# A change to a kernel

A Trainium2 kernel in Tile. Each change is traced through the code before it is run; then its result is given, and at the end why.

## The inputs

The reference program's inputs, by name, type and shape:

~~~text
L0_attn_a_x: float32 [4, 1024, 256]
L0_attn_a_W_q: float32 [256, 256]
L0_attn_a_W_k: float32 [256, 256]
L0_attn_a_W_v: float32 [256, 256]
L0_attn_a_W_o: float32 [256, 256]
L0_attn_a_W_down_kv: float32 [256, 64]
L0_attn_a_W_up_k: float32 [64, 256]
L0_attn_a_W_up_v: float32 [64, 256]
L0_attn_b_Wq: float32 [256, 256]
L0_attn_b_Wv: float32 [256, 256]
L0_attn_b_Wg: float32 [256, 256]
L0_attn_b_Wo: float32 [256, 256]
L0_attn_b_beta: float32 [16]
L0_attn_b_ln_gamma: float32 [256]
L0_attn_b_ln_beta: float32 [256]
L0_ffn_gate_w: float32 [256, 8]
L0_ffn_w1: float32 [8, 256, 1024]
L0_ffn_w2: float32 [8, 1024, 256]
L1_attn_a_qkv_w: float32 [768, 256]
L1_attn_a_out_w: float32 [256, 256]
L1_attn_b_Wi: float32 [256, 256]
L1_attn_b_Wf: float32 [256, 256]
L1_attn_b_Wg: float32 [256, 256]
L1_attn_b_conv_i: float32 [256, 4]
L1_attn_b_conv_f: float32 [256, 4]
L1_attn_b_g_norm_weight: float32 [256]
L1_attn_b_Wo: float32 [256, 256]
L1_ffn_U1: float32 [256, 64]
L1_ffn_V1: float32 [64, 1024]
L1_ffn_b1: float32 [1024]
L1_ffn_U2: float32 [1024, 64]
L1_ffn_V2: float32 [64, 256]
L1_ffn_b2: float32 [256]
~~~

## The kernel

This version passes the check below. Parts that the changes do not touch are left out, as marked.

~~~python
from contextlib import ExitStack
import numpy as np
import concourse.bass as bass
import concourse.tile as tile
from concourse import mybir
from concourse._compat import with_exitstack
F32 = mybir.dt.float32
F32R = mybir.dt.float32r
BF16 = mybir.dt.bfloat16
U32 = mybir.dt.uint32
AF = mybir.ActivationFunctionType
ALU = mybir.AluOpType
AX = mybir.AxisListType
PSUM = bass.MemoryType.PSUM
B, S, D = 4, 1024, 256
NT = B * S
TT = S // 128
H, HD = 16, 16
CH = 512
NE, CAP, HID = 8, 256, 1024
DL = 64
FF, RANK = 1024, 64
LAMBDA = 0.01
EPS = 1e-5
# ... lines 25 to 30 stand in the diff
        nc = self.nc
        self.const = ctx.enter_context(tc.tile_pool(name="const", bufs=1))
        self.dram = ctx.enter_context(tc.tile_pool(name="dram", bufs=2, space=bass.MemoryType.DRAM))
        self.ident = self.const.tile([128, 128], F32, name="ident")
        nc.sync.dma_start(self.ident, t["ident"])
        self.power = self.const.tile([128, TT], F32, name="power")
# ... lines 37 to 42 stand in the diff
                self.to = {
                    (b, c): self.dram.tile([CH, D], F32, name=f"x{b}{c}") for b in range(B) for c in range(2)
                }
            else:
                self.to = self.halves_of(self.out)
            getattr(self, phase)()
            self.res = self.to
    def halves_of(self, x):
        return {(b, c): x[(2 * b + c) * CH : (2 * b + c + 1) * CH, :] for b in range(B) for c in range(2)}
    def pool(self, ctx, name, bufs, **kw):
        return ctx.enter_context(self.tc.tile_pool(name=name, bufs=bufs, reuse_waits="tile", **kw))
    def load(self, pool, name, shape, pattern=None, tag=None, **sizes):
        tl = pool.tile(shape, F32, name=f"{name}_sb", tag=tag or name)
        src = self.t[name]
        if pattern:
            src = src.rearrange(pattern, **sizes)
        self.nc.sync.dma_start(tl, src)
        return tl
    def split(self, pool, src, name):
        nc = self.nc
        hi = pool.tile(list(src.shape), F32R, name=f"{name}_hi")
        lo = pool.tile(list(src.shape), F32R, name=f"{name}_lo")
        nc.vector.tensor_copy(hi, src)
        nc.vector.tensor_tensor(lo, src, hi.bitcast(F32), ALU.subtract)
# ... lines 67 to 84 left out
    def stats(self, work, src):
        nc = self.nc
        n = src.shape[1]
        mv = work.tile([128, n, 2], F32, name="mv")
        for i in range(n):
            st = work.tile([128, 6], F32, name="st", bufs=4)
            nc.vector.bn_stats(st, src[:, i, :])
            nc.vector.bn_aggr(mv[:, i, :], st)
        return mv
    def inv_std(self, work, var, eps):
        nc = self.nc
        n = var.shape[1]
        ve = work.tile([128, TT], F32, name="ve")
        rs = work.tile([128, TT], F32, name="rs")
        nc.vector.tensor_scalar(ve[:, :n], var, eps, None, ALU.add)
        nc.gpsimd.tensor_tensor(rs[:, :n], ve[:, :n], self.power[:, :n], ALU.pow)
        return rs
    def residual(self, b, c, work, name="xr", bufs=None):
        x = work.tile([128, 4, D], F32, name=name, bufs=bufs)
        self.nc.sync.dma_start(x, self.res[b, c].rearrange("(n p) d -> p n d", p=128))
        return x
    def norm_tok(self, b, c, work):
        nc = self.nc
        xs = self.residual(b, c, work, "xi")
# ... lines 109 to 115 stand in the diff
    def flip(self, src, ps):
        for k in range(2):
            pt = ps()
            for i in range(4):
                self.nc.tensor.transpose(
                    pt[:, i * 128 : (i + 1) * 128], src[:, i, k * 128 : (k + 1) * 128], self.ident
                )
            yield k, pt
    def flip_parts(self, src, work, ps):
        nc = self.nc
        xh = work.tile([128, 2, CH], F32R, name="ch", bufs=self.cbufs)
        xl = work.tile([128, 2, CH], F32R, name="cl", bufs=self.cbufs)
        for k, pt in self.flip(src, ps):
            nc.scalar.copy(xh[:, k, :], pt)
            nc.vector.tensor_tensor(xl[:, k, :], pt, xh[:, k, :].bitcast(F32), ALU.subtract)
        return xh, xl
    def norm(self, b, c, work, ps):
        return self.flip_parts(self.norm_tok(b, c, work), work, ps)
    def add_out(self, b, c, work, mm, ps, bias=None):
        nc = self.nc
        xr = self.residual(b, c, work)
        if bias is not None:
            nc.gpsimd.tensor_tensor(xr, xr, bias.unsqueeze(1).to_broadcast([128, 4, D]), ALU.add)
        for i in range(0, 4, 2):
            po = ps()
            for j in range(2):
                mm(po[:, j * D : (j + 1) * D], slice((i + j) * 128, (i + j + 1) * 128))
            xs = xr[:, i : i + 2, :]
            nc.vector.tensor_tensor(xs, xs, po.rearrange("p (j d) -> p j d", j=2), ALU.add)
        nc.sync.dma_start(self.to[b, c].rearrange("(n p) d -> p n d", p=128), xr)
    def weave(self, main, side, share=1.0):
        done = 0
        for i, step in enumerate(main):
            step()
# ... lines 150 to 155 left out
    def spread(self, line, steps, start, end=None):
        for i, step in enumerate(steps):
            at = start if end is None else start + (end - start) * (i + 0.5) / len(steps)
            line.append((at, len(line), step))
    def play(self, line):
        for _, _, step in sorted(line, key=lambda e: e[:2]):
            step()
    def by_rows(self, head, tail):
        for step in head(0):
            step()
        for b in range(B):
            self.weave(tail(b), head(b + 1) if b + 1 < B else [])
    def retention(self):
        nc = self.nc
        with ExitStack() as ctx:
# ... lines 171 to 174 left out
            bank = lambda: pt.tile([128, CH], F32, name="bank")
# ... lines 176 to 180 left out
            nc.vector.tensor_scalar(lam, lam, 0.5, 0.5, ALU.mult, ALU.add)
            half = p1.tile([128, 2, 2], F32, name="half")
            nc.vector.tensor_scalar(half, vec[:, :, 1:3], 0.5, None, ALU.mult)
            of = {}
            def recur(b, o):
                st = of[b]["st"] = p2.tile([128, S], F32, name="state")
                pv = self.pair(pp, wv, o, of[b]["x"])
                nc.vector.tensor_tensor_scan(st, lam[:, o : o + 1].to_broadcast([128, S]), pv, 0.0, ALU.mult, ALU.add)
            def read(b, o):
                pq = self.pair(pp, wq, o, of[b]["x"])
                nc.vector.tensor_tensor(of[b]["y"][:, o, :], pq, of[b]["st"], ALU.mult)
            def head(b):
                return self.gated_head(b, of, p2, bank, [recur, read, lambda b, o: self.gate(of[b], o, pp, wg, p2)])
            def scale(b, c):
# ... lines 195 to 197 left out
                for i in range(4):
                    nc.gpsimd.tensor_scalar(
                        yt[:, i, :], yt[:, i, :], mv[:, i, 0:1], rs[:, i : i + 1], ALU.subtract, ALU.mult
# ... lines 201 to 206 left out
        ps = pp.tile([128, 2, CH], F32, name="pj")
# ... lines 208 to 215 left out
    def gated_head(self, b, of, work, bank, parts):
# ... lines 217 to 220 left out
        steps = [start, lambda: normed(0), lambda: normed(1)]
# ... lines 222 to 260 left out
            bank = lambda: pt.tile([128, CH], F32, name="bank")
# ... lines 262 to 315 left out
            bank = lambda: pt.tile([128, CH], F32, name="bank")
# ... lines 317 to 362 left out
    def moe(self):
        nc, tc = self.nc, self.tc
        with ExitStack() as ctx:
# ... lines 366 to 369 left out
            pd = self.dram
            pt = self.pool(ctx, "moe_pt", 7, space=PSUM)
            bank = lambda: pt.tile([128, CH], F32, name="bank")
# ... lines 373 to 379 left out
            for pair in range(B // 2):
                vals = p2.tile([128, TT, 2 * NE, 5], BF16, name="vals")
                nc.vector.tensor_copy(vals[:, :, :, 0:2], place.unsqueeze(2).to_broadcast([128, TT, 2 * NE, 2]))
                rows = [pd.tile([S, D], F32, name=f"rows{i}") for i in range(2)]
# ... lines 384 to 403 left out
    def route(self, pair, m, gate, vals, rows, p1, p2, pt, bank):
        nc = self.nc
        R = 2 * NE
# ... lines 407 to 433 left out
        pr = p2.tile([128, TT, R], F32, name="pr")
# ... lines 435 to 456 left out
            nc.tensor.matmul(pc, lhsT=m["before"], rhs=flat(mask), start=True, stop=False)
# ... lines 458 to 481 left out
        nc.vector.tensor_tensor(slot, rank(sel), sel, ALU.mult)
        pc = bank()[:, : R * 2 * 5].rearrange("p (r h v) -> p r h v", r=R, h=2)
        for r in range(R):
            hot = p2.tile([128, TT, CAP], BF16, name="hot", tag="hot")
            for t in range(TT):
                nc.vector.tensor_scalar(hot[:, t, :], m["iota"], slot[:, t, r : r + 1], None, ALU.is_equal)
            for h in range(2):
                for t in range(TT):
                    nc.tensor.matmul(
# ... lines 491 to 494 left out
                        stop=t == TT - 1,
# ... lines 496 to 499 left out
        nc.vector.tensor_tensor(idx, lists[:, :, :, 0], lists[:, :, :, 1], ALU.add)
        gates = p2.tile([128, R, 2], F32, name="gates")
        nc.vector.tensor_tensor(gates, lists[:, :, :, 2], lists[:, :, :, 3], ALU.add)
        nc.vector.tensor_tensor(gates, gates, lists[:, :, :, 4], ALU.add)
        return idx, gates
    def expert(self, e, rows, acc, idx, gates, p1, p2, bank):
# ... lines 506 to 508 left out
        for name, k in (("w1", 2), ("w2", NF)):
            parts = [p2.tile([128, k, HID * D // 128 // k], F32R, name=f"{name}{p}") for p in "hl"]
            src = t[name][e].rearrange("(k p) f -> p k f", p=128)
            for q in range(2):
                ks = slice(q * k // 2, (q + 1) * k // 2)
                raw = p2.tile([128, k // 2, HID * D // 128 // k], F32, name="raw", tag="raw")
                nc.sync.dma_start(raw, src[:, ks, :])
                nc.scalar.copy(parts[0][:, ks, :], raw)
                nc.gpsimd.tensor_tensor(parts[1][:, ks, :], raw, parts[0][:, ks, :].bitcast(F32), ALU.subtract)
            w.append(parts)
        w1, w2 = w
        xg = p2.tile([128, 4, D], F32, name="xg")
        for j in range(4):
            nc.gpsimd.indirect_dma_start(
                out=xg[:, j, :],
                out_offset=None,
                in_=rows[j // 2][:, :],
                in_offset=bass.IndirectOffsetOnAxis(ap=idx[:, j // 2 * NE + e, j % 2 : j % 2 + 1], axis=0),
            )
        x = self.flip_parts(xg, p2, bank)
        hh = p2.tile([128, NF, CH], F32R, name="hh", bufs=1)
        hl = p2.tile([128, NF, CH], F32R, name="hl", bufs=1)
        for f in range(NF):
            ps = bank()
            self.project(ps, w1, slice(f * 128, (f + 1) * 128), x)
            h = p2.tile([128, CH], F32, name="h", tag="h", bufs=3)
# ... lines 535 to 537 left out
        for i in range(2):
# ... lines 539 to 552 left out
            for h in range(2):
                y = p2.tile([128, D], F32, name="yg", bufs=4)
                g = gates[:, i * NE + e, h : h + 1]
                nc.scalar.activation(y, ps[:, h * D : (h + 1) * D], AF.Copy, scale=g)
                nc.gpsimd.indirect_dma_start(
# ... lines 558 to 561 left out
                    compute_op=ALU.add,
                )
    def attention_decay(self):
        nc, tc = self.nc, self.tc
        with ExitStack() as ctx:
            p1 = self.pool(ctx, "at1", 1)
            pd = self.dram
            pm = self.pool(ctx, "at_pm", 2, space=PSUM)
            ps3 = self.pool(ctx, "at_ps", 3, space=PSUM)
            pav = self.pool(ctx, "at_av", 1, space=PSUM)
            pair_ps = lambda: pm.tile([128, 2 * CH], F32, name="mxp")
# ... lines 573 to 579 stand in the diff
                wuv = self.split(p1, self.load(p2, "a_wuv", [128, D], tag="stage"), "wuv")
                wkvd = self.latent_weight(p1, p2, bank)
            fall = self.load(p1, "fall", [128, S])
            grow = self.load(p1, "grow", [128, S])
            diag = self.load(p1, "diag", [128, 2, 128])
            p2 = self.pool(ctx, "at2", 2)
            of = {}
            self.cbufs = 2
# ... lines 588 to 594 stand in the diff
                v = p2.tile([128, CH], F32, name="v", tag="v")
                if scale == 1.0:
                    nc.vector.tensor_tensor(v, ps, table[:, at], ALU.mult)
                else:
                    nc.vector.scalar_tensor_tensor(v, ps, scale, table[:, at], ALU.mult, ALU.mult)
                hi = p2.tile([128, CH], F32R, name="vh")
                lo = p2.tile([128, CH], F32R, name="vl")
                nc.scalar.copy(hi, v)
                nc.gpsimd.tensor_tensor(lo, v, hi.bitcast(F32), ALU.subtract)
                for p, src in (("h", hi), ("l", lo)):
                    nc.sync.dma_start(of[b]["d"][name + p][o * 128 : (o + 1) * 128, at], src.bitcast(F32))
            def normed(b, c):
                of[b]["x", c] = self.norm(b, c, p2, bank)
            def queries(b, c, o):
                ps = bank()
                self.project(ps, wq, slice(o * 128, (o + 1) * 128), of[b]["x", c])
                keep(b, "qf", o, c, ps, fall, 1.0 / 16)
                keep(b, "qb", o, c, ps, grow, 1.0 / 16)
            def latent(b, c):
                ps = bank()
                self.project(ps, wkvd, slice(0, 128), of[b]["x", c])
                of[b]["lat", c] = self.stack(ps, p2, "lat")
            def keys(b, c, o):
                ps = bank()
                self.by_stack(ps, [(w[r, o * 128 : (o + 1) * 128], of[b]["lat", c][r, :]) for w, r in self.halves(wuk)])
                keep(b, "kf", o, c, ps, grow, 1.0)
                keep(b, "kb", o, c, ps, fall, 1.0)
            def values(b, c, i):
                ps = bank()
                for j in range(2):
                    ts = slice((2 * i + j) * 128, (2 * i + j + 1) * 128)
# ... lines 626 to 628 left out
                kt = 4 * c + 2 * i
                nc.scalar.copy(self.value_cols(b, kt), ps.rearrange("p (k h d) -> p k h d", k=2, h=H))
            def prepare(b):
                steps = [lambda: start(b)]
                later = []
                for c in range(2):
                    steps.append(lambda c=c: normed(b, c))
                    steps.append(lambda c=c: latent(b, c))
                    for o in range(2):
                        to = steps if o == 0 else later
                        to.append(lambda c=c, o=o: keys(b, c, o))
                        to.append(lambda c=c, o=o: queries(b, c, o))
# ... lines 641 to 658 stand in the diff
                else:
# ... lines 660 to 688 stand in the diff
                if i < 0:
                    self.strips(ps, [(CH, *f, q0)])
                elif i > 3:
# ... lines 692 to 762 stand in the diff
    def value_cols(self, b, kt):
        va = self.va[b % 2][:, kt : kt + 2, : H * 17]
# ... lines 765 to 793 stand in the diff
            if rest and width:
                todo.append((width, lo, *rest))
            lo += width
        for width, lo, w, x, at in sorted(todo, key=lambda a: a[0]):
            if width == 128:
                to = ps[:, min(lo, CH - 256) : min(lo, CH - 256) + 256] if lo + 256 > CH else ps[:, lo : lo + 256]
                rhs = x[:, at : at + 128].unsqueeze(1).to_broadcast([64, 2, 128])
                self.nc.tensor.matmul(to.rearrange("p (a b) -> p a b", a=2), lhsT=w, rhs=rhs, start=True, stop=True)
            else:
                self.nc.tensor.matmul(
                    ps[:, lo : lo + width], lhsT=w, rhs=x[:, at : at + width], start=True, stop=True
                )
    def stack(self, ps, work, name):
        nc = self.nc
        st = work.tile([128, CH], F32R, name=name)
        nc.scalar.copy(st, ps)
        nc.vector.tensor_tensor(st[64:, :], ps[64:, :], st[64:, :].bitcast(F32), ALU.subtract)
        return st
    def halves(self, w):
        return ((w[0], slice(0, 128)), (w[1], slice(0, 64)))
    def by_stack(self, out, parts):
        for n, (w, x) in enumerate(parts):
            self.nc.tensor.matmul(out, lhsT=w, rhs=x, start=n == 0, stop=n == len(parts) - 1)
    def latent_weight(self, p1, p2, bank):
# ... lines 818 to 821 left out
        nc.vector.tensor_tensor(ws, ws, wv, ALU.add)
        ps = bank()
        for o in range(2):
            for k in range(2):
                nc.tensor.matmul(
                    ps[:, o * 128 : (o + 1) * 128],
                    lhsT=ws[:, k, o * 128 : (o + 1) * 128],
                    rhs=wd[:, k, :],
                    start=k == 0,
                    stop=k == 1,
                )
# ... lines 833 to 854 stand in the diff
            p1 = self.pool(ctx, "wn1", 1)
            ps3 = self.pool(ctx, "wn_ps", 3, space=PSUM)
            pt3 = self.pool(ctx, "wn_pt", 3, space=PSUM)
            pav = self.pool(ctx, "wn_av", 2, space=PSUM)
            bank = lambda: ps3.tile([128, CH], F32, name="sc")
            tbank = lambda: pt3.tile([128, CH], F32, name="pt")
            self.cbufs = 2
            with ExitStack() as setup:
                p2 = self.pool(setup, "wn_set", 2)
                raw = self.load(p2, "r_wq", [128, 2, D], "(k p) n -> p k n", tag="stage", p=128)
                nc.vector.tensor_scalar(raw, raw, -(HD**-0.5), None, ALU.mult)
                wq = self.split(p1, raw, "r_wq")
                wk, wv, wo = (self.weight(p1, p2, f"r_{n}", D) for n in ("wk", "wv", "wo"))
            cos = self.load(p1, "cos", [128, S])
            sin = self.load(p1, "sin", [128, S])
# ... lines 870 to 874 left out
            T = [{n: p1.tile([128, 2, S], F32R, name=f"T{n}{i}") for n in "qk"} for i in range(2)]
            va = [p1.tile([128, TT, H * 17 + 15], F32, name=f"va{i}") for i in range(2)]
            vg = [p1.tile([16, H, 32], F32, name=f"vg{i}") for i in range(2)]
            for i in range(2):
                for n in "qk":
                    nc.gpsimd.memset(T[i][n].bitcast(F32), 0.0)
# ... lines 881 to 883 left out
            def start(b):
                of[b] = {
                    "d": {n + p: self.dram.tile([D, S], F32, name=f"r{n}{p}") for n in "qk" for p in "hl"},
                    "on": p2.tile([128, TT, D], F32, name="on"),
                    "sg": p2.tile([128, TT, H, 4], F32, name="sg"),
                    "ng": p2.tile([128, TT, H], F32, name="ng"),
                }
                nc.gpsimd.memset(of[b]["sg"][:, :2], BIG)
            def turned(b, c, o, n, w):
                at = slice(c * CH, (c + 1) * CH)
                ps = bank()
                self.project(ps, w, slice(o * 128, (o + 1) * 128), of[b]["x"])
                v = p2.tile([128, CH], F32, name="v")
                sh = p2.tile([128, CH], F32, name="sh")
                nc.vector.tensor_tensor(v, ps, cos[:, at], ALU.mult)
                nc.vector.stream_shuffle(sh, ps, [i ^ 1 for i in range(32)])
                nc.gpsimd.tensor_tensor(sh, sh, sin[:, at], ALU.mult)
                nc.gpsimd.tensor_tensor(v, v, sh, ALU.add)
                hi = p2.tile([128, CH], F32R, name=f"{n}h", bufs=3)
                lo = p2.tile([128, CH], F32R, name=f"{n}l", bufs=3)
                nc.scalar.copy(hi, v)
                nc.gpsimd.tensor_tensor(lo, v, hi.bitcast(F32), ALU.subtract)
                of[b][n, o] = hi, lo
                for p, src in (("h", hi), ("l", lo)):
                    nc.sync.dma_start(of[b]["d"][n + p][o * 128 : (o + 1) * 128, at], src.bitcast(F32))
                if n == "k" and c == 0:
                    of[b]["kg", o] = kg = [p2.tile([128, H, 4], F32R, name=f"kg{o}{p}") for p in "hl"]
                    for to, src in zip(kg, (hi, lo)):
                        nc.vector.tensor_tensor(
                            to,
                            src[:, :4].bitcast(F32).unsqueeze(1).to_broadcast([128, H, 4]),
                            of_head[:, o, :].unsqueeze(2).to_broadcast([128, H, 4]),
                            ALU.mult,
                        )
            def first_keys(b, c):
# ... lines 919 to 926 left out
                sb = p2.tile([64, CH], F32, name="sgc", bufs=1)
                nc.scalar.copy(sb, ps[:64, :])
                ps = bank()
                for i in range(4):
                    nc.tensor.transpose(ps[:, i * 64 : (i + 1) * 64], sb[:, i * 128 : (i + 1) * 128], self.ident[:64, :64])
                f = 2 if c == 0 else 0
                sg = of[b]["sg"][:, 4 * c : 4 * c + 4]
                nc.scalar.copy(sg[:, f:], ps[:, f * 64 : 256].rearrange("p (t h k) -> p t h k", h=H, k=4))
                nc.vector.tensor_reduce(of[b]["ng"][:, 4 * c : 4 * c + 4, :], sg, AX.X, ALU.min)
            def values(b, c, i):
                ps = bank()
                for j in range(2):
                    self.project_tok(
                        ps[:, j * D : (j + 1) * D], of[b]["x"], slice((2 * i + j) * 128, (2 * i + j + 1) * 128), wv
                    )
                kt = 4 * c + 2 * i
                to = va[b % 2][:, kt : kt + 2, : H * 17].rearrange("p k (h d) -> p k h d", d=17)[:, :, :, :HD]
                nc.scalar.copy(to, ps.rearrange("p (k h d) -> p k h d", k=2, h=H))
# ... lines 945 to 955 left out
            def prepare(b):
                steps = [lambda: start(b)]
                for c in range(2):
                    steps.append(lambda c=c: normed(b, c))
                    for n, w in (("k", wk), ("q", wq)):
                        for o in range(2):
                            steps.append(lambda c=c, o=o, n=n, w=w: turned(b, c, o, n, w))
                    steps.append(lambda c=c: first_keys(b, c))
                    for i in range(2):
                        steps.append(lambda c=c, i=i: values(b, c, i))
                return [*steps, lambda: first_values(b)]
            def fetch(b, g, n):
                for name in "qk":
                    for i, part in enumerate("hhl" if name == "q" else "hlh"):
                        src = of[b]["d"][name + part][64 * g : 64 * g + 64, :].rearrange("(p r) t -> r p t", p=2)
                        nc.sync.dma_start(T[n % 2][name][i:128:4, :, :].bitcast(F32), src)
            def scores(b, g, n, qt):
                k0 = max(qt - 1, 0) * 128
                width = 128 if qt == 0 else 256
                mask = masks[:, 0:1, :] if qt == 0 else masks[:, 1:3, :] if qt == 1 else masks[:, 3:5, :]
                mask = mask.rearrange("p a t -> p (a t)")
                if qt % 4 == 0:
                    of[b, g] = {"nm": p2.tile([128, 4, 4], F32, name="nm")}
                nm = of[b, g]["nm"]
                pr = of[b, g][qt] = p2.tile([128, 4, 256], F32, name="pr", bufs=3)
                for i in range(2):
                    ps = bank()
                    r = slice(64 * i, 64 * i + 64)
                    for p in range(2):
                        nc.tensor.matmul(
                            ps[:, p * 256 : (p + 1) * 256],
                            lhsT=T[n % 2]["q"][r, p, qt * 128 : (qt + 1) * 128],
                            rhs=T[n % 2]["k"][r, p, k0 : k0 + 256],
# ... lines 989 to 991 left out
                    for p in range(2):
                        j = 2 * p + i
                        low = nm[:, qt % 4, j : j + 1]
                        ts = p2.tile([128, 256], F32, name="ts", bufs=4)
                        nc.vector.tensor_tensor_reduce(
                            out=ts[:, :width], in0=ps[:, p * 256 : p * 256 + width], in1=mask, op0=ALU.add, op1=ALU.min,
                            scale=1.0, scalar=of[b]["ng"][:, qt, 4 * g + j : 4 * g + j + 1], accum_out=low,
                        )
                        nc.scalar.activation(pr[:, j, :width], ts[:, :width], AF.Exp, scale=-1.0, bias=low)
            def weigh(b, g, n, qt):
                qc, i = qt // 4, qt % 4
                if i == 0:
                    of[b, g]["av"] = pav.tile([128, CH], F32, name="av")
                av, pr = of[b, g]["av"], of[b, g][qt]
                kts = [0] if qt == 0 else [qt - 1, qt]
                prt = p2.tile([128, 4, 256], F32, name="prt", bufs=3)
                for p in range(2):
                    ps = tbank()
                    for j in range(2):
                        for a in range(len(kts)):
                            nc.tensor.transpose(
                                ps[:, j * 256 + a * 128 : j * 256 + (a + 1) * 128],
                                pr[:, 2 * p + j, a * 128 : (a + 1) * 128],
                                self.ident,
                            )
                    w = 128 * len(kts)
                    src = ps.rearrange("p (j t) -> p j t", j=2)[:, :, :w]
                    to = prt[:, 2 * p : 2 * p + 2, :w]
                    if p == 0:
                        nc.scalar.copy(to, src)
                    else:
                        nc.vector.tensor_copy(to, src)
                for a, kt in enumerate(kts):
                    for j in range(4):
                        h = 4 * g + j
                        nc.tensor.matmul(
                            av[32 * j : 32 * j + 32, i * 128 : (i + 1) * 128],
                            lhsT=va[b % 2][:, kt, 17 * h : 17 * h + 32],
                            rhs=prt[:, j, a * 128 : (a + 1) * 128],
                            start=i == 0 and a == 0,
                            stop=False,
                        )
            def first(b, g, n, qc):
                nm = of[b, g]["nm"]
                t = p2.tile([128, 4, 4, 4], F32, name="tg")
                nc.gpsimd.tensor_tensor(
                    t,
                    of[b]["sg"][:, 4 * qc : 4 * qc + 4, 4 * g : 4 * g + 4, :],
                    nm.unsqueeze(3).to_broadcast([128, 4, 4, 4]),
# ... lines 1041 to 1043 left out
                ps = tbank()
                for i in range(4):
                    nc.tensor.transpose(
                        ps[:16, i * 128 : (i + 1) * 128], t[:, i].rearrange("p j k -> p (j k)"), self.ident
                    )
                pg = p2.tile([16, CH], F32, name="pg", bufs=1)
                nc.scalar.copy(pg, ps[:16, :])
                av = of[b, g]["av"]
                nc.tensor.matmul(
                    av,
                    lhsT=vg[b % 2][:, 4 * g : 4 * g + 4, :].rearrange("p h d -> p (h d)"),
                    rhs=pg,
# ... lines 1056 to 1062 stand in the diff
                    for i in range(5):
                        if i < 4:
                            steps.append(lambda qt=4 * qc + i: scores(b, g, n, qt))
                        if i > 0:
                            steps.append(lambda qt=4 * qc + i - 1: weigh(b, g, n, qt))
                    steps.append(lambda qc=qc: first(b, g, n, qc))
                return steps
            def finish(b):
                for c in range(2):
                    z = self.flip_parts(of[b]["on"][:, 4 * c : 4 * c + 4, :], p2, bank)
                    self.add_out(b, c, p2, lambda po, at: self.project_tok(po, z, at, wo), bank)
            groups = [(b, g) for b in range(B) for g in range(4)]
            for step in prepare(0):
                step()
            for n in range(2):
                fetch(*groups[n], n)
            prep = []
            for n, (b, g) in enumerate(groups):
                if g == 0 and b + 1 < B:
                    prep = prepare(b + 1)
                take = -(-len(prep) // max(3 - g, 1))
                now, prep = prep[:take], prep[take:]
                self.weave(attend(b, g, n), now)
                if n + 2 < len(groups):
                    fetch(*groups[n + 2], n + 2)
                if g == 3:
                    finish(b)
# ... lines 1090 to 1093 left out
def _constants():
    c = {}
    i = np.arange(128)
    c["ident"] = np.eye(128)
# ... lines 1098 to 1100 left out
    c["place"] = np.stack(np.broadcast_arrays(i[:, None], 128 * np.arange(TT)[None, :]), 2)
    t = np.arange(S) - S // 2
    c["grow"], c["fall"] = (np.broadcast_to(np.exp(s * LAMBDA * t), (128, S)) for s in (1, -1))
    off = i[:, None] - i[None, :]
    c["diag"] = np.exp(-2 * LAMBDA * np.stack([np.maximum(off, 0), np.maximum(-off, 0)], 1))
    inv = (1.0 / ROPE_BASE ** (np.arange(0, HD, 2, dtype=np.float32) / np.float32(HD))).astype(np.float32)
    freqs = np.outer(np.arange(S, dtype=np.float32), inv)
    emb = np.concatenate([freqs, freqs], -1).astype(np.float64).T
    c["cos"] = np.tile(np.cos(emb), (8, 1))
    c["sin"] = np.tile(np.sin(emb) * np.where(np.arange(HD) % 2 == 0, -1.0, 1.0)[:, None], (8, 1))
    own, before, first = i[None, :] <= i[:, None], i[None, :] >= i[:, None], i[None, :] < N_GLOBAL
    c["masks"] = np.where(np.stack([own, before | first, own, before, own], 1), 0.0, BIG)
    h = np.arange(H)
    c["of_head"] = i[:, None, None] // HD + 8 * np.arange(2)[None, :, None] == h[None, None, :]
# ... lines 1115 to 1117 left out
    return {k: np.ascontiguousarray(v, dtype=np.float32) for k, v in c.items()}
def _layout(i):
# ... lines 1120 to 1122 left out
    o["a_wk"], o["a_wv"] = i[a + "W_k"].T, i[a + "W_v"].T
# ... lines 1124 to 1126 left out
    for k in ("q", "v", "g", "o"):
        o["b_w" + k] = i[b + "W" + k].T
    o["b_vec"] = np.stack([np.repeat(i[b + "beta"], HD), i[b + "ln_gamma"], i[b + "ln_beta"]], 1)
    for n, w in zip("qkv", i[r + "qkv_w"].reshape(3, D, D)):
        o["r_w" + n] = w.T
    o["r_wo"] = i[r + "out_w"].T
# ... lines 1133 to 1137 left out
    o["b1"] = i[lr + "b1"].reshape(FF // 128, 128).T
    o["b2"] = i[lr + "b2"].reshape(1, D)
    return o
def kernel(**inputs):
# ... lines 1142 to 1146 left out
    for name, v in {**_layout({k: np.asarray(v) for k, v in inputs.items()}), **_constants()}.items():
# ... lines 1148 to 1155 left out
~~~

## The check

Each version is built for the chip and then run in the instruction-level simulator with its race detector on. The run must end, and the outputs must be finite and agree with the reference within bounds. A version can fail by a data race, a semaphore race, a deadlock, NaN or inf, wrong values, a read of memory that it has not written, or a refusal by the build. The simulator fills memory that was never written with NaN and refuses most reads of bytes that still belong to an earlier tile. Tile gives a tile its slot at its first write; tiles of one tag take their slots in the order in which the code first writes them, while other ready work may be reordered; a deadlock over slots is found when the kernel is built.

## Change 1, to the kernel above

~~~diff
--- before.py
+++ after.py
@@ -25,6 +25,7 @@
 N_GLOBAL = 4
 ROPE_BASE = 10000.0
 BIG = 1e30
+LEAD = 1.4
 class Model:
     def __init__(self, ctx, tc, t, out):
         self.tc, self.nc, self.t, self.out = tc, tc.nc, t, out
@@ -37,6 +38,7 @@
         nc.gpsimd.memset(self.power, -0.5)
         self.res = self.halves_of(t["x"])
         self.cbufs = 2
+        self.scaler = nc.gpsimd
     def run(self, phases):
         for i, phase in enumerate(phases):
             if i + 1 < len(phases):
@@ -109,7 +111,7 @@
         mv = self.stats(work, xs)
         rs = self.inv_std(work, mv[:, :, 1], EPS)
         for i in range(4):
-            nc.vector.tensor_scalar(
+            self.scaler.tensor_scalar(
                 xs[:, i, :], xs[:, i, :], mv[:, i, 0:1], rs[:, i : i + 1], ALU.subtract, ALU.mult
             )
         return xs
@@ -573,7 +575,7 @@
             bank = lambda: ps3.tile([128, CH], F32, name="sc")
             with ExitStack() as setup:
                 p2 = self.pool(setup, "at_set", 2)
-                self.groups(p1, p2, pd)
+                self.groups(p1, p2)
                 wq = self.weight(p1, p2, "a_wq", D)
                 wo = self.weight(p1, p2, "a_wo", D)
                 wuk = self.split(p1, self.load(p2, "a_wuk", [128, D], tag="stage"), "wuk")
@@ -588,7 +590,6 @@
             def start(b):
                 of[b] = {
                     "d": {n + p: pd.tile([D, S], F32, name=f"d{n}{p}") for n in ("qf", "qb", "kf", "kb") for p in "hl"},
-                    "on": p1.tile([128, TT, D], F32, name="on"),
                 }
             def keep(b, name, o, c, ps, table, scale):
                 at = slice(c * CH, (c + 1) * CH)
@@ -641,18 +642,18 @@
                     for i in range(2):
                         later.append(lambda c=c, i=i: values(b, c, i))
                 return steps, later
-            def fetch(b, g, n):
-                self.fetch(g, n, of[b]["d"], ("qf", "qb", "kf", "kb"))
-            def maximum(b, g, n, qt, j):
-                T = self.T[n % 2]
-                r, p, qs = slice(64 * (j % 2), 64 * (j % 2) + 64), j // 2, slice(qt * 128, (qt + 1) * 128)
+            def fetch(m):
+                self.fetch(m, of[m // 8]["d"], ("qf", "qb", "kf", "kb"))
+            def maximum(m, qc, i, j):
+                T = self.T[m % 4]
+                qt = 4 * qc + i
+                r, qs = slice(64 * j, 64 * j + 64), slice(qt * 128, (qt + 1) * 128)
                 if j == 0:
-                    of[b, g, qt] = p2.tile([128, 4, 128], F32, name="dgs", bufs=12)
-                f = (T["qf"][r, p, qs], T["kf"][r, p, :])
-                k = (T["qb"][r, p, qs], T["kb"][r, p, :])
+                    of["dg", m, qt] = p2.tile([128, 2, 128], F32, name="dgs", bufs=14)
+                f = (T["qf"][r, qs], T["kf"][r, :])
+                k = (T["qb"][r, qs], T["kb"][r, :])
                 ps = pair_ps()
-                i = qt % 4
-                if qt < 4:
+                if qc == 0:
                     self.strips(ps[:, :CH], [((4 - i) * 128, *k, qt * 128), (i * 128, *f, 0)])
                     self.strips(ps[:, CH:], [(CH, *k, CH)])
                     dg, rest = ps[:, :128], ps[:, 128:]
@@ -660,29 +661,29 @@
                     self.strips(ps[:, :CH], [(CH, *f, 0)])
                     self.strips(ps[:, CH:], [((3 - i) * 128, *k, (qt + 1) * 128), ((i + 1) * 128, *f, CH)])
                     dg, rest = ps[:, -128:], ps[:, :-128]
-                mp = of[b, g]["mp"]
+                mp = of["mp", m, qc]
                 nc.vector.tensor_tensor_reduce(
-                    out=of[b, g, qt][:, j, :], in0=dg, in1=diag[:, qt // 4, :], op0=ALU.mult, op1=ALU.max,
+                    out=of["dg", m, qt][:, j, :], in0=dg, in1=diag[:, qc, :], op0=ALU.mult, op1=ALU.max,
                     scale=1.0, scalar=-BIG, accum_out=mp[:, j, i, 0:1],
                 )
                 nc.vector.tensor_reduce(mp[:, j, i, 1:2], rest, AX.X, ALU.max)
-            def shift(b, g, n, qc):
-                nm = p2.tile([128, 4, 4], F32, name="nm")
-                nc.vector.tensor_reduce(nm, of[b, g]["mp"], AX.X, ALU.max, negate=True)
-                self.max_rows(nm, n, qc, p2, bank, ("qf", "qb"))
+            def shift(m, qc):
+                nm = p2.tile([128, 2, 4], F32, name="nm")
+                nc.vector.tensor_reduce(nm, of["mp", m, qc], AX.X, ALU.max, negate=True)
+                self.max_rows(nm, m, qc, p2, bank, ("qf", "qb"))
                 for i in range(4):
-                    dg = of[b, g, 4 * qc + i]
-                    nc.gpsimd.tensor_tensor(dg, dg, nm[:, :, i].unsqueeze(2).to_broadcast([128, 4, 128]), ALU.add)
-            def maxima(b, g, n, qc):
+                    dg = of["dg", m, 4 * qc + i]
+                    nc.gpsimd.tensor_tensor(dg, dg, nm[:, :, i].unsqueeze(2).to_broadcast([128, 2, 128]), ALU.add)
+            def maxima(m, qc):
                 def start():
-                    of[b, g] = {"mp": p2.tile([128, 4, 4, 2], F32, name="mp")}
-                steps = [lambda i=i, j=j: maximum(b, g, n, 4 * qc + i, j) for i in range(4) for j in range(4)]
-                return [start, *steps, lambda: shift(b, g, n, qc)]
-            def score(b, g, n, qc, kt, j):
-                T = self.T[n % 2]
-                r, p, ks = slice(64 * (j % 2), 64 * (j % 2) + 64), j // 2, slice(kt * 128, (kt + 1) * 128)
-                f = (T["kf"][r, p, ks], T["qf"][r, p, :])
-                k = (T["kb"][r, p, ks], T["qb"][r, p, :])
+                    of["mp", m, qc] = p2.tile([128, 2, 4, 2], F32, name="mp")
+                steps = [lambda i=i, j=j: maximum(m, qc, i, j) for i in range(4) for j in range(2)]
+                return [start, *steps, lambda: shift(m, qc)]
+            def score(m, qc, kt, j):
+                T = self.T[m % 4]
+                r, ks = slice(64 * j, 64 * j + 64), slice(kt * 128, (kt + 1) * 128)
+                f = (T["kf"][r, ks], T["qf"][r, :])
+                k = (T["kb"][r, ks], T["qb"][r, :])
                 q0 = qc * CH
                 ps = bank()
                 i = kt - 4 * qc
@@ -692,71 +693,78 @@
                     self.strips(ps, [(CH, *k, q0)])
                 else:
                     self.strips(ps, [(i * 128, *k, q0), (128,), ((3 - i) * 128, *f, q0 + (i + 1) * 128)])
-                    nc.tensor.transpose(ps[:, i * 128 : (i + 1) * 128], of[b, g, kt][:, j, :], self.ident)
+                    nc.tensor.transpose(ps[:, i * 128 : (i + 1) * 128], of["dg", m, kt][:, j, :], self.ident)
                 pr = p2.tile([128, CH], F32, name="pr", bufs=8)
                 nc.scalar.activation(pr, ps, AF.Exp)
                 return pr
-            def attend(b, g, n, qc):
-                order = [*range(4 * qc, 4 * qc + 4), *(kt for kt in range(TT) if kt // 4 != qc)]
+            def attend(t):
+                pairs = [(m, qc) for m, qc in ((t - 1, 1), (t, 0)) if 0 <= m < 8 * B]
+                order = {
+                    qc: [*range(4 * qc, 4 * qc + 4), *(kt for kt in range(TT) if kt // 4 != qc)] for qc in range(2)
+                }
                 waiting = []
                 st = {}
-                def weigh(kt, prs):
-                    if kt == order[0]:
+                def weigh(s, prs):
+                    if s == 0:
                         st["av"] = pav.tile([128, CH], F32, name="av")
-                    for j in range(4):
+                    for (m, qc, j), pr in prs:
+                        r = 64 * (m % 2) + 32 * j
                         nc.tensor.matmul(
-                            st["av"][32 * j : 32 * j + 32, :],
-                            lhsT=self.value_lhs(b, kt, 4 * g + j),
-                            rhs=prs[j],
-                            start=kt == order[0],
-                            stop=kt == order[-1],
+                            st["av"][r : r + 32, :],
+                            lhsT=self.value_lhs(m // 8, order[qc][s], 2 * (m % 8) + j),
+                            rhs=pr,
+                            start=s == 0,
+                            stop=s == TT - 1,
                         )
-                    if kt == order[-1]:
-                        self.divide(st["av"], of[b]["on"][:, 4 * qc : 4 * qc + 4, 64 * g : 64 * g + 64], p2, bank)
-                def step(kt):
-                    waiting.append((kt, [score(b, g, n, qc, kt, j) for j in range(4)]))
+                    if s == TT - 1:
+                        to = {}
+                        for m, qc in pairs:
+                            b = m // 8
+                            if (b, qc) not in of:
+                                of[b, qc] = p2.tile([128, 4, D], F32, name="on", bufs=3)
+                            to[m % 2] = of[b, qc][:, :, 32 * (m % 8) : 32 * (m % 8) + 32]
+                        self.divide(st["av"], to, p2, bank)
+                def step(s):
+                    prs = [((m, qc, j), score(m, qc, order[qc][s], j)) for j in range(2) for m, qc in pairs]
+                    waiting.append((s, prs))
                     if len(waiting) > 1:
                         weigh(*waiting.pop(0))
-                return [*(lambda kt=kt: step(kt) for kt in order), lambda: weigh(*waiting.pop(0))]
+                return [*(lambda s=s: step(s) for s in range(TT)), lambda: weigh(*waiting.pop(0))]
             def finish(b, c):
-                z = self.flip_parts(of[b]["on"][:, 4 * c : 4 * c + 4, :], p2, bank)
+                z = self.flip_parts(of[b, c], p2, bank)
                 self.add_out(b, c, p2, lambda po, at: self.project_tok(po, z, at, wo), bank)
             line = []
-            for n in range(4 * B):
-                b, g = n // 4, n % 4
-                if g == 0:
-                    first, later = prepare(b)
-                    if b == 0:
-                        self.spread(line, first, -5, -4)
-                        self.spread(line, later, -2.5, -0.5)
-                    else:
-                        self.spread(line, first, 8 * b - 8, 8 * b - 4)
-                        self.spread(line, later, 8 * b - 4, 8 * b - 0.5)
-                self.spread(line, [lambda b=b, g=g, n=n: fetch(b, g, n)], max(2 * n - 2, n - 4))
+            for b in range(B):
+                first, later = prepare(b)
+                if b == 0:
+                    self.spread(line, first, -5, -4)
+                    self.spread(line, later, -1.5, -0.1)
+                else:
+                    self.spread(line, first, 8 * b - 8, 8 * b - 4)
+                    self.spread(line, later, 8 * b - 4, 8 * b - 0.5)
+                for c in range(2):
+                    self.spread(line, [lambda b=b, c=c: finish(b, c)], 8 * b + 8.4 + c)
+            for m in range(8 * B):
+                self.spread(line, [lambda m=m: fetch(m)], max(m - 2, 0.1 * m - 3.5))
                 for qc in range(2):
-                    u = 2 * n + qc
-                    self.spread(line, maxima(b, g, n, qc), u - 1.5, u - 0.5)
-                    self.spread(line, attend(b, g, n, qc), u, u + 1)
-                if g == 3:
-                    self.spread(line, [lambda b=b, c=c: finish(b, c) for c in range(2)], 8 * b + 8.2, 8 * b + 8.8)
+                    self.spread(line, maxima(m, qc), m + qc - LEAD, m + qc - LEAD + 1)
+            for t in range(8 * B + 1):
+                self.spread(line, attend(t), t, t + 1)
             self.play(line)
-    def groups(self, p1, setup, pd):
-        nc = self.nc
-        self.T = [
-            {n: p1.tile([128, 2, S], F32R, name=f"T{n}{i}") for n in ("qf", "qb", "kf", "kb")} for i in range(2)
-        ]
+    def groups(self, p1, setup):
+        nc = self.nc
+        self.T = [{n: p1.tile([128, S], F32R, name=f"T{n}{i}") for n in ("qf", "qb", "kf", "kb")} for i in range(4)]
         ones4 = setup.tile([4, S], F32, name="ones4", bufs=1)
-        zeros4 = setup.tile([4, 2 * S], F32, name="zeros4", bufs=1)
+        zeros4 = setup.tile([4, S], F32, name="zeros4", bufs=1)
         nc.vector.memset(ones4, 1.0)
         nc.vector.memset(zeros4, 0.0)
-        self.zeros = pd.tile([4, 2, S], F32, name="zeros", bufs=1)
-        nc.sync.dma_start(self.zeros, zeros4.rearrange("p (a t) -> p a t", a=2))
+        self.zeros = self.dram.tile([4, S], F32, name="zeros", bufs=1)
+        nc.sync.dma_start(self.zeros, zeros4)
         for T in self.T:
-            for n, tl in T.items():
-                nc.gpsimd.memset(tl.bitcast(F32), 0.0)
+            for i, (n, tl) in enumerate(T.items()):
+                (nc.gpsimd if i % 2 else nc.vector).memset(tl.bitcast(F32), 0.0)
                 if n[0] == "k":
-                    for p in range(2):
-                        nc.sync.dma_start(tl[3:128:32, p, :].bitcast(F32), ones4)
+                    nc.sync.dma_start(tl[3:128:32, :].bitcast(F32), ones4)
         self.va = [p1.tile([128, TT, H * 17 + 15], F32, name=f"va{i}") for i in range(2)]
         for va in self.va:
             nc.gpsimd.memset(va, 1.0)
@@ -765,29 +773,29 @@
         return va.rearrange("p k (h d) -> p k h d", d=17)[:, :, :, :HD]
     def value_lhs(self, b, kt, h):
         return self.va[b % 2][:, kt, 17 * h : 17 * h + 32]
-    def fetch(self, g, n, d, names):
-        nc = self.nc
+    def fetch(self, m, d, names):
+        nc = self.nc
+        ch = 32 * (m % 8)
         for name in names:
-            tl = self.T[n % 2][name]
+            tl = self.T[m % 4][name]
             if name[0] == "q":
-                nc.sync.dma_start(tl[3:128:32, :, :].bitcast(F32), self.zeros)
+                nc.sync.dma_start(tl[3:128:32, :].bitcast(F32), self.zeros)
             for i, part in enumerate("hhl" if name[0] == "q" else "hlh"):
-                src = d[name + part][64 * g : 64 * g + 64, :].rearrange("(p r) t -> r p t", p=2)
-                nc.sync.dma_start(tl[i:128:4, :, :].bitcast(F32), src)
-    def max_rows(self, nm, n, qc, work, bank, names):
-        nc = self.nc
-        both = work.tile([128, 4, 2, 4], F32R, name="both")
+                nc.sync.dma_start(tl[i:128:4, :].bitcast(F32), d[name + part][ch : ch + 32, :])
+    def max_rows(self, nm, m, qc, work, bank, names):
+        nc = self.nc
+        both = work.tile([128, 2, 2, 4], F32R, name="both")
         nc.vector.tensor_copy(both[:, :, 0, :], nm)
         nc.vector.tensor_tensor(both[:, :, 1, :], nm, both[:, :, 0, :].bitcast(F32), ALU.subtract)
         ps = bank()
-        nc.tensor.transpose(ps[:32, :128], both.bitcast(F32).rearrange("p j h q -> p (j h q)"), self.ident)
-        rows = work.tile([32, 128], F32R, name="rows")
-        nc.scalar.copy(rows, ps[:32, :128])
-        dr = self.dram.tile([32, 128], F32, name="dr")
+        nc.tensor.transpose(ps[:16, :128], both.bitcast(F32).rearrange("p j h q -> p (j h q)"), self.ident)
+        rows = work.tile([16, 128], F32R, name="rows")
+        nc.scalar.copy(rows, ps[:16, :128])
+        dr = self.dram.tile([16, 128], F32, name="dr", bufs=4)
         nc.sync.dma_start(dr, rows.bitcast(F32))
-        src = dr.rearrange("(p x q) t -> x p (q t)", p=2, x=4)
+        src = dr.rearrange("(x q) t -> x (q t)", x=4)
         for name in names:
-            nc.sync.dma_start(self.T[n % 2][name][3:128:32, :, qc * CH : (qc + 1) * CH].bitcast(F32), src)
+            nc.sync.dma_start(self.T[m % 4][name][3:128:32, qc * CH : (qc + 1) * CH].bitcast(F32), src)
     def strips(self, ps, parts):
         lo, todo = 0, []
         for width, *rest in parts:
@@ -833,22 +841,25 @@
         w = p2.tile([128, 2, 128], F32, name="wkvd")
         nc.scalar.copy(w, ps[:, :256].rearrange("p (k n) -> p k n", k=2))
         return self.split(p1, w, "wkvd")
-    def divide(self, av, on, work, bank):
-        nc = self.nc
+    def divide(self, av, to, work, bank):
+        nc = self.nc
+        n = 64 * max(to) + 64
         osb = work.tile([128, CH], F32, name="osb", tag="v")
-        nc.scalar.copy(osb, av)
+        nc.scalar.copy(osb[:n], av[:n])
         ps = bank()
         for i in range(4):
-            nc.tensor.transpose(ps[:, i * 128 : (i + 1) * 128], osb[:, i * 128 : (i + 1) * 128], self.ident)
+            nc.tensor.transpose(ps[:, i * 128 : i * 128 + n], osb[:n, i * 128 : (i + 1) * 128], self.ident[:n, :n])
         p4 = ps.rearrange("p (i j d) -> p i j d", i=4, j=4)
-        rc = work.tile([128, 4, 4], F32, name="rc")
-        nc.vector.reciprocal(rc, p4[:, :, :, HD])
-        nc.vector.tensor_tensor(
-            on.rearrange("p i (j d) -> p i j d", j=4),
-            p4[:, :, :, :HD],
-            rc.unsqueeze(3).to_broadcast([128, 4, 4, HD]),
-            ALU.mult,
-        )
+        for x, on in to.items():
+            rc = work.tile([128, 4, 2], F32, name="rc")
+            js = slice(2 * x, 2 * x + 2)
+            nc.vector.reciprocal(rc, p4[:, :, js, HD])
+            nc.vector.tensor_tensor(
+                on.rearrange("p i (j d) -> p i j d", j=2),
+                p4[:, :, js, :HD],
+                rc.unsqueeze(3).to_broadcast([128, 4, 2, HD]),
+                ALU.mult,
+            )
     def attention_window(self):
         nc = self.nc
         with ExitStack() as ctx:
@@ -1056,7 +1067,8 @@
                     start=False,
                     stop=True,
                 )
-                self.divide(av, of[b]["on"][:, 4 * qc : 4 * qc + 4, 64 * g : 64 * g + 64], p2, tbank)
+                to = {x: of[b]["on"][:, 4 * qc : 4 * qc + 4, 64 * g + 32 * x : 64 * g + 32 * x + 32] for x in range(2)}
+                self.divide(av, to, p2, tbank)
             def attend(b, g, n):
                 steps = []
                 for qc in range(2):
~~~

### Trace

1. The hunks, in order.
 - `LEAD = 1.4`; `self.scaler = nc.gpsimd`; `norm_tok` scales `xs` on GpSimd.
 - `groups(p1, p2)`; `"on"` leaves `p1` for tag `on` in `p2`, `bufs=3`.
 - `fetch(m)`, `maximum`, `shift`, `maxima`, `score`: a unit is now a pair of heads `m` (0 to 31), with tiles `self.T[m % 4]`, `dgs` [128, 2, 128] at `bufs=14`, and `mp` and `nm` halved.
 - `attend(t)`, t = 0 to 32, joins `(t - 1, 1)` and `(t, 0)` in one `av` bank (pool `pav`, 1 buffer); `finish` reads `of[b, c]`; the schedule is new.
 - `groups`, class `fetch`, `max_rows`: four sets of [128, S] tiles, `zeros` [4, S], `dr` [16, 128] at `bufs=4`.
 - `divide(av, to, ...)` copies the first `n` rows; the window phase calls it with two entries.

2. `self.scaler.tensor_scalar`: `xs`, `mv` and `rs` are SBUF tiles, and GpSimd is barred only from PSUM, as the Trainium skill's PSUM page states. `rs` is also written on GpSimd, but Tile adds the semaphores. `retention` uses the same operand form. Closed.

3. Space. T was 2 × 4 × 8 KiB and is 4 × 4 × 4 KiB, both 64 KiB. `on` goes from 8 to 3 × 4 = 12 KiB; `dgs` from 24 to 14 KiB. The sum falls. PSUM holds 2 × 2 + 3 + 1 = 8 banks, unchanged.

4. Can `dgs` run out of slots? Maxima for u = m + qc span u − 1.4 to u − 0.4 in 10 steps, so new tiles come two at a time at u − 1.25, −1.05, −0.85 and −0.65, and `shift` at u − 0.45. `attend(u)` has 9 steps; its transposes run at u + 0.056, 0.167, 0.278 and 0.389, each retiring two. Batch u + 1 is written at u − 0.25, −0.05, +0.15 and +0.35. Live counts from 8: 10, 12, 10 (first read), 12, 10, 8, 10, 8. The peak of 12 fits in 14. `mp`: two live, finished at u − 0.45, next pair at u − 0.35; two buffers hold.

5. Is T overwritten early? `fetch(m)` runs at `max(m - 2, 0.1 * m - 3.5)`, which is m − 2 for every m from 0. T[m % 4] is last read by `score` at s = 7 of `attend(m + 1)`, at m + 1.83; `fetch(m + 4)` is at m + 2. Are sources ready? Keys and queries with o = 0 are written by −4 for b = 0, before `fetch(0)` at −2; o = 1 by −0.1, before `fetch(4)` at 2. For b = 1, o = 0 finishes by 4 and o = 1 by 7.5, with fetches 8 and 12 at 6 and 10. Closed.

6. Rows of T. `tl[i:128:4]` with i = 0 to 2 takes 32 partitions from `ch : ch + 32`. Row 3 and its steps of 32 give 3, 35, 67, 99: two per head of 64 rows. `dr` row order (j h q) viewed as `(x q) t` has x = (j0 hi, j0 lo, j1 hi, j1 lo), which matches. `shift(m, 0)` writes only columns 0 to 511 of q, so `maximum(m, 1)` with queries in 512 to 1023 still meets zeros. Closed.

7. `ch`/`cl`, two buffers. First writes around 8b now go: z(b−1, 0) at 0.4, x(b+1, 0) at 0.667, z(b−1, 1) at 1.4, x(b+1, 1) at 2.444. x(b+1, 0) stays live until `later`. Each z is consumed in its own step, so one slot always becomes free for the next tile when slots come from a free pool. No cycle there. `va` for b = 2 is written from 12 on, after its last read for b = 0 at t = 8. `on`: (b, 0) is complete at 8b + 7.94 and read at 8.4; (b, 1) complete at 8.94 and read at 9.4. Three slots hold.

8. `pr`: a step makes four tiles while four wait, so 8 of 8; `weigh` of the old four precedes the next step. Closed.

9. The `av` tile, by trips. `r = 64 * (m % 2) + 32 * j`.
 - t = 0: pairs = [(0, 0)], rows 0 to 63 written. `to = {0: ...}`, `n = 64 * max(to) + 64` = 64, and `osb[:64]` is copied from `av[:64]`. Covered.
 - t = 15: pairs (14, 1) and (15, 0), rows 0–63 and 64–127 written; n = 128. Covered. Each `start=s == 0` clears only its own quadrant, so the four groups in the bank do not disturb each other.
 - t = 32: (31, 1) stays and (32, 0) is dropped by `m < 8 * B`. m % 2 = 1, so r = 64 and 96. Rows 0 to 63 of this `av` get no matmul. `to = {1: ...}`, n = 64 + 64 = 128.

10. Does anything else write rows 0 to 63 of that last tile? `st["av"] = pav.tile(...)` is a fresh tile, and only the `matmul` in `weigh` writes it. Its slot is the single `pav` bank, whose rows 0 to 63 still hold the tile of t = 31, from pair (30, 1). Then `nc.scalar.copy(osb[:n], av[:n])` reads all 128 rows. That is a read of bytes that still belong to an earlier tile, which the simulator refuses. The values would not matter to the result, since only `js = slice(2, 4)` is used afterwards, but the read itself is made on every schedule.

11. Remaining: `divide` in the window phase has `to` with keys 0 and 1, n = 128. There `weigh` writes `32 * j` for j = 0 to 3 and the final matmul covers the bank, so all rows are written. The transpose with n = 64 uses `self.ident[:n, :n]`, which is legal, and its unwritten PSUM columns are not read at t = 0.

12. Weighing. Slots, T reuse, row layout, space and operands close. One fault is certain: at t = 32 the lone odd pair fills rows 64 to 127 while `n` is counted from row 0. No earlier failure was found, so the forecast is a refused read of another tile's bytes in the last `attend` of `attention_decay`. The remaining doubt is how finely the simulator keeps ownership by partition.

Verdict before the run: it reads memory that it has not written, or goes out of bounds (chance of passing: 17 in 100).

### Result

The version read memory that it had not written, or went out of bounds.

~~~text
RuntimeError: Attempt to read data for psum tensor av_12734 (id: 1750) accessed memory that's potentially conflicting with
  - av_12524 (line 709, id: 1716)
~~~

## Trying a fix

Steps 9 and 10 found it. `av_12734` is the tile of t = 32; `av_12524`, from line 709 too, still owns its unwritten rows 0 to 63. Rows should follow a pair's place in `pairs`, so that a lone pair starts at row 0, as at t = 0.

~~~diff
--- before.py
+++ after.py
@@ -709,5 +709,5 @@
                         st["av"] = pav.tile([128, CH], F32, name="av")
                     for (m, qc, j), pr in prs:
-                        r = 64 * (m % 2) + 32 * j
+                        r = 64 * pairs.index((m, qc)) + 32 * j
                         nc.tensor.matmul(
                             st["av"][r : r + 32, :],
@@ -719,9 +719,9 @@
                     if s == TT - 1:
                         to = {}
-                        for m, qc in pairs:
+                        for x, (m, qc) in enumerate(pairs):
                             b = m // 8
                             if (b, qc) not in of:
                                 of[b, qc] = p2.tile([128, 4, D], F32, name="on", bufs=3)
-                            to[m % 2] = of[b, qc][:, :, 32 * (m % 8) : 32 * (m % 8) + 32]
+                            to[x] = of[b, qc][:, :, 32 * (m % 8) : 32 * (m % 8) + 32]
                         self.divide(st["av"], to, p2, bank)
                 def step(s):
~~~

At t = 32 the pair (31, 1) now fills rows 0 to 63, `to` has key 0 and n is 64, the shape already used at t = 0. Two pairs still fill all 128 rows, and both the matmuls and `divide` take the same index, so heads reach their own columns of `on`. No tile or slot count changes. What remains is a fault in the last steps or in a later phase, hidden by the stop; that risk is modest. Chance of passing: 86 in 100.

The patched version passed the check.

The run confirms that no refused read remains at t = 32 and that all outputs agree with the reference; the patched version was not run on a chip. It cures the fault: the single pair starts at row 0, so every row that `divide` copies is written. Nothing of the change is given up. `divide` still counts `n` from row 0, but every printed caller now passes keys that start at 0.

## Why change 1 failed

The deciding rule, that most reads of bytes which still belong to an earlier tile are refused, is the check's. It holds whether or not the values are used. Before the change one `attend` took four heads of one group, and `weigh` wrote `32 * j` for j = 0 to 3 on every call, so all 128 rows of `av` were written before the copy.

On a chip those rows would hold the finite sums of pair (30, 1), and after the transpose only `js = slice(2, 4)`, columns 64 to 127 of each 128, is read. By the code only the checker objects; not run on a chip.

The trace in hindsight. Steps 9 and 10 decided it, with the partner missing at t = 32 and `n` counted from row 0.

The first result settles step 12's doubt: ownership is judged finely enough to see half a bank's rows. The patched version's pass bears out that steps 2 to 8 and 11 hid no second fault that the check meets.

To carry over. When work is regrouped so that a shared PSUM tile is filled by several members, trace the first and last trips where a member is missing, and check that the read range has the lower bound of what was written as well as the upper.
